# A change to a kernel

A Trainium2 kernel in raw Bass. Each change is traced through the code before it is run; then its result is given, and at the end why.

## The inputs

From the reference program:

~~~python
kernel_name = 'mk_adj_resnorm_d1_adj_r2_5f6a17'
_drawn_inputs = setup_inputs
def setup_inputs(seed: int=0):
    np.random.seed(seed)
    _w = jnp.asarray
    def _rec_inputs():
        import jax
        import jax.numpy as jnp
        _gk = jax.random.key(seed)
        x = -9.806e-05 + 1 * jax.random.normal(jax.random.fold_in(_gk, 1), (2048, 128), jnp.float32)
        _a = jax.random.bernoulli(jax.random.fold_in(_gk, 2), 0.00195312, (2048, 2048))
        _a = jnp.logical_or(_a, jnp.swapaxes(_a, -1, -2))
        _a = jnp.logical_or(_a, jnp.eye(2048, dtype=bool))
        _af = _a.astype(jnp.float32)
        _af = _af * jax.random.uniform(jax.random.fold_in(_gk, 3), (2048, 2048), jnp.float32, 0.05, 1)
        adj = _af
        return (x, adj)
    x, adj = _rec_inputs()
    def _L0_gnn_setup():
        import jax, jax.numpy as jnp
        import numpy as np
        N_NODE = 2048
        N_FEA_IN = 128
        N_FEA_OUT = 128
        key = jax.random.key(seed)
        k_x, k_a, k_w, k_att = jax.random.split(key, 4)
        stdv_w = 1.0 / np.sqrt(N_FEA_OUT)
        stdv_a = 1.0 / np.sqrt(2 * N_FEA_OUT)
        X = jax.random.normal(k_x, (N_NODE, N_FEA_IN), dtype=jnp.float32)
        A = jax.random.uniform(k_a, (N_NODE, N_NODE), dtype=jnp.float32)
        W = jax.random.uniform(k_w, (N_FEA_IN, N_FEA_OUT), minval=-stdv_w, maxval=stdv_w, dtype=jnp.float32)
        a = jax.random.uniform(k_att, (1, 2 * N_FEA_OUT), minval=-stdv_a, maxval=stdv_a, dtype=jnp.float32)
        return {'X': X, 'A': A, 'W': W, 'a': a}
    _L0_gnn_all = _L0_gnn_setup()
    _L0_gnn_in = {k: v for k, v in _L0_gnn_all.items() if k in ('W', 'a')}
    del _L0_gnn_all
    return {'x': x, 'adj': adj, 'L0_gnn_W': _L0_gnn_in['W'], 'L0_gnn_a': _L0_gnn_in['a']}
def setup_inputs(seed=0):
    import zlib
    import numpy as np
    out = dict(_drawn_inputs(seed))
    spreads = {}
    factors = {}
    for name, (base, spread) in spreads.items():
        noise = np.random.default_rng([zlib.crc32(name.encode()), seed]).standard_normal(out[name].shape)
        drawn = base * np.exp(spread * noise) if base else spread * noise
        out[name] = jnp.asarray(drawn.astype(out[name].dtype))
    for name, factor in factors.items():
        out[name] = (out[name] * factor).astype(out[name].dtype)
    return out
~~~

## The kernel

This version passes the check below. Parts that the changes do not touch are left out, as marked.

~~~python
import concourse.bass as bass
from concourse import mybir
from contextlib import ExitStack
import numpy as np
P = 128
W = 512
FEAT = 128
SLOPE = 0.01
EPS = 1e-5
TINY = 1e-18
# ... lines 11 to 18 stand in the diff
def constants():
    q = np.arange(P)
    b = (q % 32) // NB
    cols = [np.where(b == 0, 1.0, SLOPE), np.where(b == 0, q % NB, -(q % NB)), 1.0 - b, -1.0 * b]
    rows = np.concatenate([np.arange(NB) + NB - 1.0, np.arange(NS) * 1.0])
    cst = np.concatenate([np.stack(cols, 1), np.broadcast_to(rows, (P, rows.size))], 1).astype(np.float32)
    before = (q[:, None] < q[None, :]).astype(np.float32)
    ids = np.stack(np.broadcast_arrays(np.arange(NB)[None, :], q[:, None]), 2).astype(np.float32)
    return cst, before, ids
def graph_attention_layernorm(nc, xT, x, adjT, w, wT, a2, cst, before, ids, out):
    F32 = mybir.dt.float32
    F16 = mybir.dt.float16
    BF16 = mybir.dt.bfloat16
# ... lines 32 to 35 left out
    AX = mybir.AxisListType
    N = NODES
    NC = N // W
    NP2 = NB // 2
    H = N // 2
    NG = 3
    ctx = ExitStack()
    with ctx:
        def sb(name, shape, dt=F32):
            return ctx.enter_context(nc.sbuf_tensor(name, shape, dt))
        def sem(name):
            return ctx.enter_context(nc.semaphore(name))
        def dram(name, shape, dt=F32):
            return nc.dram_tensor(name, shape, dt, kind="Internal").ap()
        Ahi = sb("Ahi", [P, NB, N], F16)
        Alo = sb("Alo", [P, NB, N], F16)
        stage = sb("stage", [P, NG * H])
        rrow = sb("rrow", [P, N])
        crow = sb("crow", [P, N])
        D = sb("D", [P, 2, NS, P], F16)
        xws = sb("xws", [P, N])
        tmp = sb("tmp", [P, N])
        wgt = sb("wgt", [P, N], F16)
        sums = sb("sums", [P, N], F16)
        E = sb("E", [P, 2, NB, R], F16)
        rcol = sb("rcol", [P, NB])
        ccol = sb("ccol", [P, NB])
        rs = sb("rs", [P, NB])
        cs = sb("cs", [P, NB])
        rank = sb("rank", [P, 2, NB])
        ranku = sb("ranku", [P, NB], U32)
        rest = sb("rest", [P, NB])
# ... lines 68 to 74 stand in the diff
        xwp = sb("xwp", [P, 2, FEAT])
        ends = sb("ends", [P, 2, NB])
        sc = sb("sc", [P, 8])
        t16 = sb("t16", [P, 4, NB])
        eexp = sb("eexp", [P, 2, NB])
        steps = sb("steps", [P, 2, NS])
        lohi = sb("lohi", [P, 2, NB], I32)
        jk = sb("jk", [P, NS], I32)
        mask = sb("mask", [P, NB])
        epst = sb("epst", [P, 2])
        stats = sb("stats", [P, NB, 6])
        mv = sb("mv", [P, NB, 2])
        rstd = sb("rstd", [P, NB])
        cj = sb("cj", [P, 2])
        z16 = sb("z16", [P, P], F16)
        xTs = tmp
        wTs = stage[:, N:N + FEAT]
        ws = stage[:, N + FEAT:N + 2 * FEAT]
        wa = stage[:, N + 2 * FEAT:N + 4 * FEAT].rearrange("p (i q) -> p i q", i=2)
        vals = xws[:, 0:5 * NB].bitcast(BF16).rearrange("p (i b v) -> p i b v", i=2, v=5)
        sorted5 = xws[:, 128:128 + 10 * NB].rearrange("p (i b v) -> p i b v", i=2, v=5)
        tie = xws[:, 384:384 + 3 * P // 2].bitcast(BF16).rearrange("p (i q) -> p i q", i=3)
        tri = xws[:, 640:640 + P]
        idt = xws[:, 768:768 + 2 * NB].rearrange("p (b v) -> p b v", v=2)
        flags = [D[:, :, :, :].rearrange("p a s j -> p (a s j)")[:, i * N:(i + 1) * N].bitcast(BF16) for i in range(3)]
        ramp16 = wgt
        st = [stage[:, g * H:(g + 1) * H] for g in range(NG)]
        q_t = [crow[:, 0:W], crow[:, W:2 * W]]
        lz_t = [crow[:, 2 * W:3 * W], crow[:, 3 * W:4 * W]]
        L_t = [stage[:, 0:W], stage[:, W:2 * W]]
        att = [stage[:, (2 + i) * W:(3 + i) * W] for i in range(4)]
        BT = rrow
        Bn = crow
        Bs = xws
        B16 = D[:, :, 0:NB, :]
        HT = rrow
        xs = stage[:, 0:N]
# ... lines 112 to 125 stand in the diff
            bt_sb b_t b_sb b_out b_in0 b_in1 bhi_done blo_done ht ht_sb h_t x_in var std y_ready stored""".split()
        S = {n: sem(n) for n in names}
        block = ctx.enter_context(nc.Block())
        def wait_lo(engine, n):
# ... lines 130 to 140 stand in the diff
            sp.dma_start(a2s[:, :], a2).then_inc(S["in_w"], 16)
            sp.dma_start(xTs[:, :], xT).then_inc(S["in_x"], 16)
            sp.dma_start(ws[:, :], w).then_inc(S["in_x"], 16)
            sp.dma_start(tri[:, :], before).then_inc(S["in_c"], 16)
            sp.dma_start(idt[:, :, :], ids).then_inc(S["in_c"], 16)
            sp.dma_start(cstt[:, :], cst).then_inc(S["in_c"], 16)
            sp.wait_ge(S["xw_sb"], 1)
            sp.dma_start(d_xw.rearrange("(b p) f -> p b f", p=P), stage[:, 0:N].rearrange("p (b f) -> p b f", b=NB)
                         ).then_inc(S["xw_out"], 16)
            sp.wait_ge(S["perm_r"], 1)
            sp.dma_start(d_rs, rs[:, :]).then_inc(S["rs_out"], 16)
# ... lines 152 to 161 stand in the diff
            for g in range(2):
                sp.dma_start(Bs[:, g * N // 2:(g + 1) * N // 2].rearrange("p (b f) -> p b f", b=NB // 2),
                             d_b.rearrange("(b p) f -> p b f", p=P)[:, g * NB // 2:(g + 1) * NB // 2, :]).then_inc(S[f"b_in{g}"], 16)
            for c in range(NC):
                sp.wait_ge(S["y_ready"], c + 1)
                sp.dma_start(out.rearrange("(b p) f -> p b f", p=P)[:, 4 * c:4 * c + 4, :],
                             y[:, 4 * c:4 * c + 4, :]).then_inc(S["stored"], 16)
            sp.wait_ge(S["stored"], 16 * NC)
        @block.gpsimd
        def _(pool):
            nc.gpsimd.memset(ident[:, :], 1.0).then_inc(S["const"], 1)
            nc.gpsimd.memset(epst[:, 0:1], EPS).then_inc(S["const"], 1)
            nc.gpsimd.memset(epst[:, 1:2], TINY).then_inc(S["const"], 1)
            nc.gpsimd.memset(E[:, :, :, :], 0.0).then_inc(S["e_zero"], 1)
            pool.wait_ge(S["const"], 3)
            nc.gpsimd.affine_select(out=ident[:, :], in_=ident[:, :], compare_op=ALU.is_equal, fill=0.0, base=0,
                                    pattern=[[-1, P]], channel_multiplier=1).then_inc(S["const"], 1)
# ... lines 179 to 184 stand in the diff
            def fetch(n):
                b, h = divmod(n, 2)
                if n >= NG:
                    wait_lo(pool, n - NG)
                nc.gpsimd.indirect_dma_start(
                    out=st[n % NG], out_offset=None, in_=rows,
                    in_offset=bass.IndirectOffsetOnAxis(ap=perm[:, 0, h, b:b + 1], axis=0)).then_inc(S[f"g{n % NG}"], 16)
            for n in range(NG):
# ... lines 193 to 210 stand in the diff
                    for c in range(NC):
                        t = (J0 + u) * NC + c
                        if c == 0:
                            if not first:
                                pool.wait_ge(S["q_ready"], t - NC)
                            nc.gpsimd.tensor_copy(cj[:, u:u + 1], cs[:, bass.ds(J0 + u, 1)]).then_inc(S["cj_ready"], 1)
                            pool.wait_ge(S["cj_ready"], J0 + u + 1)
                        if not (first and u == 0 and c < 2):
                            pool.wait_ge(S["lz_ready"], t - 1)
                        nc.gpsimd.tensor_tensor(q_t[c % 2], rrow[:, c * W:(c + 1) * W],
                                                cj[:, u:u + 1].to_broadcast([P, W]), ALU.add).then_inc(S["q_ready"], 1)
            pair(0, True)
            with pool.Fori(1, NP2) as p:
                pair(2 * p, False)
            for b in range(NB):
                if b % 4 == 0:
                    pool.wait_ge(S["b_sb"], b // 4 + 1)
                nc.gpsimd.indirect_dma_start(
                    out=d_b, out_offset=bass.IndirectOffsetOnAxis(ap=ranku[:, b:b + 1], axis=0),
                    in_=Bn[:, b * FEAT:(b + 1) * FEAT], in_offset=None).then_inc(S["b_out"], 16)
        def transpose_back(pe, c):
            pe.wait_ge(S["ht_sb"], c + 1)
            for b in range(4 * c, 4 * c + 4):
                mm = nc.tensor.transpose(num[c][:, (b % 4) * P:(b % 4 + 1) * P], HT[:, b * P:(b + 1) * P], ident[:, :])
            mm.then_inc(S["h_t"], 1)
        @block.tensor
        def _(pe):
            pe.wait_ge(S["in_w"], 32)
            nc.tensor.matmul(bt[0][:, 0:2], wTs[:, :], a2s[:, :], start=True, stop=True).then_inc(S["p_wa"], 1)
            pe.wait_ge(S["in_x"], 32)
            pe.wait_ge(S["wa_sb"], 1)
            pe.wait_ge(S["const"], 4)
            for i in (1, 0):
                if i == 0:
                    pe.wait_ge(S["r_even"], 2)
                    pe.wait_ge(S["r_odd"], 2)
                for c in range(NC):
# ... lines 248 to 250 left out
                for b in range(NB):
                    if i and b % 4 == 0:
                        h, c = divmod(b // 4, 2)
                        pe.wait_ge(S["r_odd"] if c else S["r_even"], h + 1)
                    mm = nc.tensor.transpose(bt[2 + i][:, 32 * b:32 * b + 32], (rrow if i else crow)[0:32, b * P:(b + 1) * P],
                                             ident[0:32, 0:32])
                mm.then_inc(S["p_col"], 1)
            for b in range(NB):
                mm = nc.tensor.matmul(num[b // 4][:, (b % 4) * P:(b % 4 + 1) * P], xTs[:, b * P:(b + 1) * P], ws[:, :],
                                      start=True, stop=True)
            mm.then_inc(S["p_xw"], 1)
            def sort_step(i, step):
                f = i * 2 * NB + step
                fl = flags[f % 3]
# ... lines 265 to 271 stand in the diff
                                              start=(b == 0 and kb == 0), stop=(b == NB - 1), skip_group_check=True)
                    else:
                        mm = nc.tensor.matmul(bt[1][:, 5 * kb:5 * kb + 5], fl[:, kb * P:(kb + 1) * P], vals[:, i, b, :],
                                              start=(b == 0 and kb == 0), stop=(b == NB - 1), skip_group_check=True)
                if step < NB:
                    mm = nc.tensor.matmul(bt[0][:, b:b + 1], tie[:, f % 3, :], onesb[:, :], start=False, stop=(b == NB - 1),
                                          skip_group_check=True)
                mm.then_inc(S["flags_used"], 1)
            pe.wait_ge(S["const"], 5)
            for step in range(2 * NB):
                sort_step(0, step)
            pe.wait_ge(S["xw_sb"], 1)
# ... lines 284 to 292 stand in the diff
                wait_lo(pe, n)
                for c in (2 * h, 2 * h + 1):
# ... lines 295 to 301 stand in the diff
                    pe.wait_ge(S["xwp_ready"], J + 1)
# ... lines 303 to 316 stand in the diff
                        else:
                            pe.wait_ge(S["att_ready"], t - NC + 1)
                        nc.tensor.matmul(num[c], wgt[0:R, bass.ds(J * P, P)], sums[0:R, c * W:(c + 1) * W],
                                         start=True, stop=False, skip_group_check=True)
                        with pe.Fori(lo, hi1) as k:
                            slot = J + (NB - 1) - k
                            for i, (d, a) in enumerate(((0, Ahi), (0, Alo), (1, Ahi))):
                                nc.tensor.matmul(num[c], D[:, d, bass.ds(slot, 1), :], a[:, bass.ds(k, 1), c * W:(c + 1) * W],
                                                 start=False, stop=(i == 2), skip_group_check=True)
                        nc.tensor.matmul(num[c][:, 0:1], z16[:, :], z16[:, 0:1], start=False, stop=True,
                                         skip_group_check=True).then_inc(S["num_ready"], 1)
                        if not (first and u == 0 and c < LAG):
                            pu, pc = divmod(u * NC + c - LAG, NC)
# ... lines 330 to 334 left out
            def transpose_b(c):
                pe.wait_ge(S["bt_sb"], c + 1)
                for b in range(4 * c, 4 * c + 4):
                    mm = nc.tensor.transpose(num[c][:, (b % 4) * P:(b % 4 + 1) * P], BT[:, b * P:(b + 1) * P], ident[:, :])
                mm.then_inc(S["b_t"], 1)
            for c in range(NC - LAG, NC):
                add_bt(NB - 1, 1, c, False, True)
                transpose_b(c - 1)
            transpose_b(NC - 1)
            for c in range(NC):
                for k in range(NB):
                    if c == 0 and k % (NB // 2) == 0:
                        pe.wait_ge(S["blo_done"], k // (NB // 2) + 1)
                    for i, (d, a) in enumerate(((0, Ahi), (0, Alo), (1, Ahi))):
                        mm = nc.tensor.matmul(bt[c], B16[:, d, k, :], a[:, k, c * W:(c + 1) * W],
                                              start=(k == 0 and i == 0), stop=(k == NB - 1 and i == 2))
                mm.then_inc(S["ht"], 1)
                if c:
                    transpose_back(pe, c - 1)
            transpose_back(pe, NC - 1)
        @block.scalar
        def _(act):
            nc.scalar.preload_act_table_set("natural_log_exp_and_others")
            for c in (0, 2):
                act.wait_ge(S["p_row"], c + 1)
                nc.scalar.copy(rrow[:, c * W:(c + 1) * W], num[c]).then_inc(S["r_even"], 1)
            act.wait_ge(S["p_row"], 2 * NC)
            nc.scalar.copy(crow[:, :], ps[:, 0:4, :].rearrange("p c w -> p (c w)")).then_inc(S["row_c"], 1)
            act.wait_ge(S["p_xw"], 1)
            nc.scalar.copy(stage[:, 0:N], ps[:, 0:4, :].rearrange("p c w -> p (c w)")).then_inc(S["xw_sb"], 1)
            act.wait_ge(S["m_ready"], 1)
            nc.scalar.activation(eexp[:, 0, :], rs[:, :], ACT.Exp, bias=sc[:, 0:1]).then_inc(S["e_exp"], 1)
            nc.scalar.activation(eexp[:, 1, :], rs[:, :], ACT.Exp, bias=sc[:, 1:2], scale=SLOPE).then_inc(S["e_exp"], 1)
            for n in range(2 * NB):
# ... lines 369 to 388 stand in the diff
                act.wait_ge(S["sub_done"], t + 1)
                nc.scalar.activation(L_t[c % 2], L_t[c % 2], ACT.Exp, bias=sc[:, 4:5]).then_inc(S["exp_done"], 1)
            def pair(J0, first):
                for u in range(2):
                    J = J0 + u
                    for c in range(NC):
                        t = J * NC + c
                        if c == 0:
                            if not first:
                                act.wait_ge(S["bt_added"], (J - 1) * NC)
                            nc.scalar.copy(xwp[:, u, :], xws[:, bass.ds(J * FEAT, FEAT)]).then_inc(S["xwp_ready"], 1)
                        act.wait_ge(S["num_ready"], t + 1)
                        if not (first and u == 0 and c < 2):
                            act.wait_ge(S["att_ready"], t - 1)
                        nc.scalar.activation(L_t[c % 2], num[c], ACT.Square, scale=1.0 / 256).then_inc(S["sq_done"], 1)
                        act.wait_ge(S["sq_done"], t + 1)
                        nc.scalar.activation(L_t[c % 2], L_t[c % 2], ACT.Ln, bias=epst[:, 1:2]).then_inc(S["ln_done"], 1)
# ... lines 406 to 410 left out
            exp_of(NB * NC - 1, 1)
            def b_out(c):
                act.wait_ge(S["b_t"], c + 1)
                nc.scalar.activation(Bn[:, c * W:(c + 1) * W], num[c], ACT.Identity).then_inc(S["b_sb"], 1)
            for c in range(NC):
                act.wait_ge(S["bt_added"], (NB - 1) * NC + c + 1)
                nc.scalar.activation(BT[:, c * W:(c + 1) * W], bt[c], ACT.Identity).then_inc(S["bt_sb"], 1)
                if c:
                    b_out(c - 1)
            b_out(NC - 1)
            for g in range(2):
                act.wait_ge(S[f"b_in{g}"], 16)
                nc.scalar.copy(B16[:, 0, g * NB // 2:(g + 1) * NB // 2, :].rearrange("p b f -> p (b f)"),
                               Bs[:, g * N // 2:(g + 1) * N // 2]).then_inc(S["bhi_done"], 1)
            for c in range(NC):
                act.wait_ge(S["ht"], c + 1)
                nc.scalar.copy(HT[:, c * W:(c + 1) * W], bt[c]).then_inc(S["ht_sb"], 1)
            for c in range(NC):
                act.wait_ge(S["var"], c + 1)
                nc.scalar.activation(rstd[:, 4 * c:4 * c + 4], mv[:, 4 * c:4 * c + 4, 1], ACT.Sqrt, bias=epst[:, 0:1]
                                     ).then_inc(S["std"], 1)
        @block.vector
        def _(dve):
            chain = [0]
            def link(ins):
                chain[0] += 1
                ins.then_inc(S["v"], 1)
                dve.wait_ge(S["v"], chain[0])
            V = nc.vector
            dve.wait_ge(S["p_wa"], 1)
            V.tensor_copy(wa[:, :, :], bt[0][:, 0:2].unsqueeze(2).to_broadcast([P, 2, P])).then_inc(S["wa_sb"], 1)
            for c in (1, 3):
                dve.wait_ge(S["p_row"], c + 1)
                V.tensor_copy(rrow[:, c * W:(c + 1) * W], num[c]).then_inc(S["r_odd"], 1)
            dve.wait_ge(S["in_c"], 48)
            link(V.memset(z16[:, :], 0.0))
            def values(i, col):
                link(V.tensor_copy(vals[:, i, :, 0:2], idt[:, :, :]))
                link(V.tensor_copy(vals[:, i, :, 2], col[:, :]))
                link(V.tensor_tensor(rest[:, :], col[:, :], vals[:, i, :, 2], ALU.subtract))
# ... lines 451 to 472 stand in the diff
                    link(V.tensor_copy(ranku[:, :], bt[0][:, 0:NB]))
                V.tensor_copy(rank[:, i, :], bt[0][:, 0:NB]).then_inc(S["ranked_sb"], 1)
                dve.wait_ge(S["ranked_sb"], i + 1)
            def fetch_places(i, out_col, done):
                dve.wait_ge(S["flags_used"], (i + 1) * 2 * NB)
                s5 = sorted5[:, i, :, :]
                V.tensor_copy(s5.rearrange("p b v -> p (b v)"), bt[1][:, 0:5 * NB]).then_inc(S["placed"], 1)
                dve.wait_ge(S["placed"], i + 1)
                link(V.scalar_tensor_tensor(rest[:, :], s5[:, :, 0], float(P), s5[:, :, 1], ALU.mult, ALU.add))
                V.tensor_scalar(perm[:, i, 0, :], rest[:, :], 2.0, None, ALU.mult)
                V.tensor_scalar(perm[:, i, 1, :], rest[:, :], 2.0, 1.0, ALU.mult, ALU.add)
                link(V.tensor_copy(perm[:, i, 2, :], rest[:, :]))
                link(V.tensor_tensor(rest[:, :], s5[:, :, 3], s5[:, :, 4], ALU.add))
                V.tensor_tensor(out_col[:, :], rest[:, :], s5[:, :, 2], ALU.add).then_inc(S[done], 1)
                dve.wait_ge(S[done], 1)
            dve.wait_ge(S["p_col"], 1)
            V.tensor_copy(rcol[:, :], bt[3][:, 0:W:W // NB]).then_inc(S["rcol_sb"], 1)
            dve.wait_ge(S["rcol_sb"], 1)
            dve.wait_ge(S["r_even"], 2)
            dve.wait_ge(S["r_odd"], 2)
            dve.wait_ge(S["ramp"], 1)
            values(0, rcol)
# ... lines 495 to 501 stand in the diff
            V.tensor_scalar(sc[:, 1:2], sc[:, 7:8], -SLOPE, None, ALU.mult).then_inc(S["m_ready"], 1)
            dve.wait_ge(S["row_c"], 1)
            dve.wait_ge(S["p_col"], 2)
            V.tensor_copy(ccol[:, :], bt[2][:, 0:W:W // NB]).then_inc(S["ccol_sb"], 1)
            dve.wait_ge(S["ccol_sb"], 1)
            values(1, ccol)
            dve.wait_ge(S["e_exp"], 2)
            dve.wait_ge(S["e_zero"], 1)
            Ef = [E[:, d, :, :].rearrange("p b r -> p (b r)") for d in range(2)]
            for d in range(2):
                for g in range(3):
                    for br in range(2):
                        o = 32 * g + NB * br
                        dst = Ef[d][:, o:o + (R + 1) * (NB - 1) + 1:R + 1]
                        if d == 0:
                            i = V.tensor_copy(dst, eexp[:, br, :])
                        else:
                            i = V.tensor_tensor(dst, eexp[:, br, :], Ef[0][:, o:o + (R + 1) * (NB - 1) + 1:R + 1], ALU.subtract)
                i.then_inc(S["e_ready"], 1)
# ... lines 521 to 527 stand in the diff
                link(V.scalar_tensor_tensor(sc[:, 3:4], sc[:, 2:3], SLOPE, sc[:, 2:3], ALU.mult, ALU.max))
                link(V.tensor_scalar(sc[:, 4:5], sc[:, 3:4], -1.0, None, ALU.mult))
                link(V.tensor_scalar(sc[:, 5:6], sc[:, 3:4], -1.0, DSCALE, ALU.mult, ALU.add))
                link(V.scalar_tensor_tensor(sc[:, 6:7], ends[:, 0, 0:1], cstt[:, 0:1], sc[:, 5:6], ALU.mult, ALU.add))
                jk3 = tmp[:, 0:NB * NB].rearrange("p (j k) -> p j k", j=NB)
                for o, (re, ce, op) in enumerate(((rmin, cmin, ALU.is_gt), (rmax, cmax, ALU.is_le))):
                    link(V.tensor_tensor(jk3, ce.unsqueeze(2).to_broadcast([P, NB, NB]), re.unsqueeze(1).to_broadcast([P, NB, NB]), ALU.add))
                    link(V.tensor_scalar(jk3, jk3, 0.0, None, op))
                    link(V.tensor_reduce(t16[:, o, :], jk3, AX.X, ALU.add))
                lo, hi = t16[:, 0, :], t16[:, 1, :]
                link(V.tensor_scalar(lo, lo, float(NB - 1), None, ALU.min))
                link(V.tensor_scalar(hi, hi, -1.0, float(NB - 1), ALU.mult, ALU.add))
# ... lines 540 to 545 stand in the diff
                link(V.tensor_tensor(s3, t16[:, 2, :].unsqueeze(1).to_broadcast([P, NS, NB]),
                                     ramp.unsqueeze(2).to_broadcast([P, NS, NB]), ALU.is_lt))
                link(V.tensor_reduce(steps[:, 0, :], s3, AX.X, ALU.add))
                link(V.tensor_scalar(steps[:, 0, :], steps[:, 0, :], float(NB - 1), None, ALU.min))
                link(V.tensor_tensor(steps[:, 1, :], steps[:, 0, :], ramp, ALU.subtract))
                link(V.tensor_scalar(steps[:, 1, :], steps[:, 1, :], float(NB - 1), 0.0, ALU.add, ALU.max))
                link(V.tensor_scalar(steps[:, 1, :], steps[:, 1, :], float(NB - 1), None, ALU.min))
                link(V.tensor_scalar(jk[:, :], steps[:, 0, :], float(P), None, ALU.mult))
# ... lines 554 to 609 stand in the diff
                                ALU.subtract).then_inc(S["sums_sb"], 1)
            def att_of(t, c, first):
                dve.wait_ge(S["exp_done"], t + 1)
                if not first:
                    dve.wait_ge(S["bt_added"], t - NC + 1)
                V.scalar_tensor_tensor(att[c], num[c], 1.0 / 256, L_t[c % 2], ALU.mult, ALU.mult).then_inc(S["att_ready"], 1)
            def pair(J0, first):
                for u in range(2):
                    J = J0 + u
                    for c in range(NC):
                        t = J * NC + c
                        dve.wait_ge(S["q_ready"], t + 1)
                        if not (first and u == 0 and c < 2):
                            dve.wait_ge(S["sub_done"], t - 1)
                        V.scalar_tensor_tensor(lz_t[c % 2], q_t[c % 2], SLOPE, q_t[c % 2], ALU.mult, ALU.max).then_inc(S["lz_ready"], 1)
                        dve.wait_ge(S["lz_ready"], t + 1)
                        dve.wait_ge(S["ln_done"], t + 1)
                        V.tensor_tensor(L_t[c % 2], lz_t[c % 2], L_t[c % 2], ALU.subtract).then_inc(S["sub_done"], 1)
                        if not (first and u == 0 and c == 0):
                            att_of(t - 1, (c - 1) % NC, first and (u == 0 or c == 0))
# ... lines 630 to 632 left out
            att_of(NB * NC - 1, NC - 1, False)
            for g in range(2):
                dve.wait_ge(S["bhi_done"], g + 1)
                gb = slice(g * NB // 2, (g + 1) * NB // 2)
                V.tensor_tensor(B16[:, 1, gb, :].rearrange("p b f -> p (b f)"), Bs[:, g * N // 2:(g + 1) * N // 2],
                                B16[:, 0, gb, :].rearrange("p b f -> p (b f)"), ALU.subtract).then_inc(S["blo_done"], 1)
            dve.wait_ge(S["x_in"], 16)
            dve.wait_ge(S["b_out"], 16 * NB)
            for c in range(NC):
# ... lines 642 to 644 left out
                link(V.tensor_tensor(yc, xs[:, c * W:(c + 1) * W], num[c], ALU.add))
# ... lines 646 to 653 left out
                for b in blocks:
                    i = V.tensor_scalar(y[:, b, :], y[:, b, :], mv[:, b, 0:1], rstd[:, b:b + 1], ALU.subtract, ALU.mult)
                i.then_inc(S["y_ready"], 1)
def kernel(x, adj, L0_gnn_W, L0_gnn_a):
# ... lines 658 to 660 left out
    cst, before, ids = constants()
    arrays = {
# ... lines 663 to 667 left out
        "a2": np.ascontiguousarray(a.reshape(2, FEAT).T),
# ... lines 669 to 678 left out
~~~

## The check

Each version is built for the chip and then run in the instruction-level simulator with its race detector on. The run must end, and the outputs must be finite and agree with the reference within bounds. A version can fail by a data race, a semaphore race, a deadlock, NaN or inf, wrong values, a read of memory that it has not written, or a refusal by the build. The simulator fills memory that was never written with NaN and refuses most reads of bytes that still belong to an earlier tile. The race detector takes semaphore waits and drains, with what follows from them, as order. Queue order serves between TensorE's matmuls and transposes, except in the row-tile case below; on another engine it does not order a compute instruction's write after an earlier compute instruction's read, whatever the distance. It also counts as data races, when nothing orders them, two engines on one PSUM bank and 32-partition quadrant, reads included; two matmuls from different row tiles of one tiling mode into one bank and quadrant; and two Pool instructions in which different Q7 cores both read or both write the same 16 partitions, the cores being counted from each operand's start partition. A wait on an engine's compute instruction covers its earlier compute instructions. Most reads of SBUF or PSUM bytes last written under another tensor's name are refused, padding included.

## Change 1, to the kernel above

~~~diff
--- before.py
+++ after.py
@@ -11,8 +11,8 @@
 NODES = 2048
 NB = NODES // P
 NS = 2 * NB - 1
-BATCH = ((0, NB), (NB, NS))
-STAIR = 24
+BATCH = tuple((s, min(s + NB // 2, NS)) for s in range(0, NS, NB // 2))
+STAIR = NB + 3
 LOS = 4
 R = 96
 DSCALE = 8 * float(np.log(2.0))
@@ -68,7 +68,6 @@
         perm = sb("perm", [P, 2, 3, NB], U32)
         onesb = sb("onesb", [P, 1], BF16)
         rslot = sb("rslot", [P, NS])
-        csT = sb("csT", [NB, P])
         cstt = sb("cstt", [P, 4 + NB + NS])
         ident = sb("ident", [P, P])
         a2s = sb("a2s", [P, 2])
@@ -112,14 +111,13 @@
         y = crow[:, :].rearrange("p (b f) -> p b f", b=NB)
         d_xw = dram("d_xw", [N, FEAT])
         d_rs = dram("d_rs", [P, NB])
-        d_cs = dram("d_cs", [NB, P])
         d_b = dram("d_b", [N, FEAT])
         ps = ctx.enter_context(nc.psum_tensor("ps", [P, 8, W], F32))
         num = [ps[:, c, :] for c in range(NC)]
         bt = [ps[:, NC + c, :] for c in range(NC)]
         names = """in_w in_x in_c p_wa wa_sb p_row p_col r_even r_odd row_c rcol_sb ccol_sb p_xw xw_sb xw_out const
-            ramp vals0 vals1 flags flags_used tied ranked ranked_sb placed found perm_r perm_c rs_out cs_t cs_sb cs_out
-            ends_in crow_in
+            ramp vals0 vals1 flags flags_used tied ranked ranked_sb placed found perm_r perm_c rs_out
+            flags_pool ends_in crow_t crow_sb slots_ready mask_ready
             g0 g1 g2 hi_done lo_dve lo_pool e_zero e_ready p_sums sums_hi sums_sb m_ready e_exp v jk_ready d_z d_lz d_exp d_hi d_lo
             w_exp w_m w_hi w_lo xws_in
             cj_ready num_ready q_ready lz_ready sq_done ln_done sub_done exp_done att_ready bt_added xwp_ready
@@ -130,11 +128,35 @@
             engine.wait_ge(S["lo_dve"], n + 1 - (n + 1) // LOS)
             if n + 1 >= LOS:
                 engine.wait_ge(S["lo_pool"], (n + 1) // LOS)
+        def batch(i):
+            s0, s1 = BATCH[i]
+            o = (i % 2) * (N // 2)
+            return (tmp[:, o:o + (s1 - s0) * P], [D[:, d, s0:s1, :].rearrange("p s j -> p (s j)") for d in range(2)], s1)
+        def on_pool(i, step):
+            return (i * 2 * NB + step) % 3 == 2 and step >= NB
+        def pool_flags(i, step):
+            return sum(on_pool(*divmod(f, 2 * NB)) for f in range(i * 2 * NB + step))
         def c_steps(n):
             if n < NB // 2:
                 return range(2 * n, 2 * n + 2)
             n -= 1
             return range(2 * n, 2 * n + 2) if NB // 2 <= n < NB else range(0)
+        def make_flags(engine, E_, i, row, col, step, done):
+            f = i * 2 * NB + step
+            fl = flags[f % 3]
+            b = step % NB
+            if f >= 3:
+                engine.wait_ge(S["flags_used"], f - 2)
+            if step < NB:
+                v = col[:, b:b + 1]
+                m = (b + 1) * P
+                E_.tensor_scalar(fl[:, 0:m], row[:, 0:m], v, None, ALU.is_lt)
+                if m < N:
+                    E_.tensor_scalar(fl[:, m:N], row[:, m:N], v, None, ALU.is_le)
+                E_.scalar_tensor_tensor(tie[:, f % 3, :], row[:, b * P:m], v, tri[:, :], ALU.is_equal, ALU.mult
+                                        ).then_inc(S[done], 1)
+            else:
+                E_.tensor_scalar(fl[:, :], ramp16[:, :], rank[:, i, b:b + 1], None, ALU.is_equal).then_inc(S[done], 1)
         @block.sync
         def _(sp):
             sp.dma_start(wTs[:, :], wT).then_inc(S["in_w"], 16)
@@ -152,10 +174,6 @@
             sp.wait_ge(S["rs_out"], 16)
             sp.dma_start(ends[:, 0, :], d_rs[0:1, :].to_broadcast([P, NB])).then_inc(S["ends_in"], 16)
             sp.dma_start(ends[:, 1, :], d_rs[P - 1:P, :].to_broadcast([P, NB])).then_inc(S["ends_in"], 16)
-            sp.wait_ge(S["cs_sb"], 1)
-            sp.dma_start(d_cs, csT[:, :]).then_inc(S["cs_out"], 16)
-            sp.wait_ge(S["cs_out"], 16)
-            sp.dma_start(crow[:, :], d_cs.rearrange("b p -> (b p)").unsqueeze(0).to_broadcast([P, N])).then_inc(S["crow_in"], 16)
             sp.wait_ge(S["bt_added"], NB * NC)
             sp.dma_start(xs.rearrange("p (b f) -> p b f", b=NB), x.rearrange("(b p) f -> p b f", p=P)).then_inc(S["x_in"], 16)
             sp.wait_ge(S["b_out"], 16 * NB)
@@ -179,6 +197,17 @@
             nc.gpsimd.iota(ramp16[:, :], pattern=[[1, N]], base=0, channel_multiplier=0,
                            allow_small_or_imprecise_dtypes=True).then_inc(S["ramp"], 1)
             nc.gpsimd.memset(onesb[:, :], 1.0).then_inc(S["const"], 1)
+            pool.wait_ge(S["const"], 5)
+            pool.wait_ge(S["ramp"], 1)
+            pool.wait_ge(S["in_c"], 48)
+            pool.wait_ge(S["rcol_sb"], 1)
+            pool.wait_ge(S["r_even"], 2)
+            pool.wait_ge(S["r_odd"], 2)
+            for step in range(2 * NB):
+                if step == NB:
+                    pool.wait_ge(S["ranked_sb"], 1)
+                if on_pool(0, step):
+                    make_flags(pool, nc.gpsimd, 0, rrow, rcol, step, "flags_pool")
             pool.wait_ge(S["perm_r"], 1)
             pool.wait_ge(S["xw_out"], 16)
             rows = adjT.rearrange("k (h i) -> (k h) i", h=2)
@@ -193,18 +222,31 @@
                 fetch(n)
             for n in range(2 * NB):
                 b, h = divmod(n, 2)
+                if n == NB // 2 + 1:
+                    pool.wait_ge(S["ranked_sb"], 2)
+                for step in c_steps(n):
+                    if on_pool(1, step):
+                        make_flags(pool, nc.gpsimd, 1, crow, ccol, step, "flags_pool")
                 if n % LOS == LOS - 1:
                     pool.wait_ge(S["hi_done"], n + 1)
                     nc.gpsimd.tensor_tensor(Alo[:, b, h * H:(h + 1) * H], st[n % NG], Ahi[:, b, h * H:(h + 1) * H],
                                             ALU.subtract).then_inc(S["lo_pool"], 1)
                 if n + NG < 2 * NB:
                     fetch(n + NG)
-            pool.wait_ge(S["perm_c"], 1)
-            for b in range(NB):
-                nc.gpsimd.indirect_dma_start(
-                    out=xws[:, b * FEAT:(b + 1) * FEAT], out_offset=None, in_=d_xw,
-                    in_offset=bass.IndirectOffsetOnAxis(ap=perm[:, 1, 2, b:b + 1], axis=0)).then_inc(S["xws_in"], 16)
-            pool.wait_ge(S["w_exp"], 1)
+                if n == STAIR + 1:
+                    pool.wait_ge(S["mask_ready"], 1)
+                    pool.wait_ge(S["w_exp"], 1)
+                    w3 = tmp[0:R, :].rearrange("p (b j) -> p b j", b=NB)
+                    nc.gpsimd.tensor_tensor(w3, w3, mask[0:R, :].unsqueeze(2).to_broadcast([R, NB, P]), ALU.mult
+                                            ).then_inc(S["w_m"], 1)
+                if n == STAIR + 2:
+                    pool.wait_ge(S["w_hi"], 1)
+                    nc.gpsimd.tensor_tensor(wgt[64:R, :], tmp[64:R, :], wgt[64:R, :], ALU.subtract).then_inc(S["w_lo"], 1)
+                if STAIR + 3 <= n < STAIR + 11:
+                    for b in range(2 * (n - STAIR - 3), 2 * (n - STAIR - 2)):
+                        nc.gpsimd.indirect_dma_start(
+                            out=xws[:, b * FEAT:(b + 1) * FEAT], out_offset=None, in_=d_xw,
+                            in_offset=bass.IndirectOffsetOnAxis(ap=perm[:, 1, 2, b:b + 1], axis=0)).then_inc(S["xws_in"], 16)
             pool.wait_ge(S["d_z"], NS)
             def pair(J0, first):
                 for u in range(2):
@@ -265,7 +307,10 @@
                 b = step % NB
                 if i and b == 0:
                     pe.wait_ge(S["ranked_sb"] if step < NB else S["placed"], 1)
-                pe.wait_ge(S["flags"], f + 1)
+                if on_pool(i, step):
+                    pe.wait_ge(S["flags_pool"], pool_flags(i, step) + 1)
+                else:
+                    pe.wait_ge(S["flags"], f + 1 - pool_flags(i, step))
                 for kb in range(NB):
                     if step < NB:
                         mm = nc.tensor.matmul(bt[0][:, kb:kb + 1], fl[:, kb * P:(kb + 1) * P], onesb[:, :],
@@ -284,9 +329,12 @@
             for n in range(2 * NB):
                 for step in c_steps(n):
                     sort_step(1, step)
-                if n == NB + 3:
+                if n == NB + 2:
                     pe.wait_ge(S["perm_c"], 1)
-                    nc.tensor.transpose(bt[2][0:NB, 0:P], cs[:, :], ident[:, :]).then_inc(S["cs_t"], 1)
+                    for b in range(NB):
+                        mm = nc.tensor.matmul(bt[b // 4][:, (b % 4) * P:(b % 4 + 1) * P], cs[:, b:b + 1].to_broadcast([P, P]),
+                                              ident[:, :], start=True, stop=True)
+                    mm.then_inc(S["crow_t"], 1)
                 if n == 0:
                     pe.wait_ge(S["e_ready"], 2)
                 b, h = divmod(n, 2)
@@ -295,7 +343,8 @@
                     for i, (e, a) in enumerate(((0, Ahi), (0, Alo), (1, Ahi))):
                         mm = nc.tensor.matmul(ps[0:R, c, :], E[:, e, b, :], a[:, b, c * W:(c + 1) * W],
                                               start=(b == 0 and i == 0), stop=(b == NB - 1 and i == 2))
-            mm.then_inc(S["p_sums"], 1)
+                if b == NB - 1:
+                    mm.then_inc(S["p_sums"], 1)
             def add_bt(J, u, c, first, last):
                 t = J * NC + c
                 if c == 0:
@@ -303,14 +352,21 @@
                 pe.wait_ge(S["att_ready"], t + 1)
                 nc.tensor.matmul(bt[c], xwp[:, u, :], att[c], start=first, stop=last).then_inc(S["bt_added"], 1)
             pe.wait_ge(S["w_lo"], 1)
-            pe.wait_ge(S["d_lo"], 2)
+            pe.wait_ge(S["d_lo"], len(BATCH))
             LAG = 3
+            def ends_of(J):
+                return (pe.value_load(lohi[0:1, 0, bass.ds(J, 1)], min_val=0, max_val=NB - 1),
+                        pe.value_load(lohi[0:1, 1, bass.ds(J, 1)], min_val=1, max_val=NB))
             def pair(J0, first, last):
                 for u in range(2):
                     J = J0 + u
-                    lo = pe.value_load(lohi[0:1, 0, bass.ds(J, 1)], min_val=0, max_val=NB - 1)
-                    hi1 = pe.value_load(lohi[0:1, 1, bass.ds(J, 1)], min_val=1, max_val=NB)
+                    if u == 0:
+                        lo, hi1 = ends_of(J)
+                    else:
+                        lo, hi1 = lo_next, hi1_next
                     for c in range(NC):
+                        if u == 0 and c == NC - 1:
+                            lo_next, hi1_next = ends_of(J + 1)
                         t = J * NC + c
                         if first and u == 0:
                             pe.wait_ge(S["sums_sb"], c + 1)
@@ -369,20 +425,37 @@
                 b, h = divmod(n, 2)
                 act.wait_ge(S[f"g{n % NG}"], 16 * (n // NG + 1))
                 nc.scalar.copy(Ahi[:, b, h * H:(h + 1) * H], st[n % NG]).then_inc(S["hi_done"], 1)
-                if n in (STAIR + 3, STAIR + 5):
-                    i = (n - STAIR - 3) // 2
-                    s0, s1 = BATCH[i]
-                    m = (s1 - s0) * P
-                    act.wait_ge(S["d_lz"], i + 1)
-                    nc.scalar.activation(tmp[:, 0:m], tmp[:, 0:m], ACT.Exp, bias=sc[:, 5:6]).then_inc(S["d_exp"], 1)
-                    act.wait_ge(S["d_exp"], i + 1)
-                    nc.scalar.copy(D[:, 0, s0:s1, :].rearrange("p s j -> p (s j)"), tmp[:, 0:m]).then_inc(S["d_hi"], 1)
-            act.wait_ge(S["d_lo"], 2)
-            nc.scalar.activation(tmp[0:R, :], crow[0:R, :], ACT.Exp, bias=sc[0:R, 6:7], scale=cstt[0:R, 0:1]).then_inc(S["w_exp"], 1)
-            act.wait_ge(S["w_m"], 1)
-            nc.scalar.copy(wgt[0:R, :], tmp[0:R, :]).then_inc(S["w_hi"], 1)
-            act.wait_ge(S["p_sums"], 1)
+                if n == NB + 2:
+                    act.wait_ge(S["crow_t"], 1)
+                    nc.scalar.copy(crow[:, :], ps[:, 4:8, :].rearrange("p c w -> p (c w)")).then_inc(S["crow_sb"], 1)
+                if n == STAIR + 1:
+                    act.wait_ge(S["slots_ready"], 1)
+                    nc.scalar.activation(tmp[0:R, :], crow[0:R, :], ACT.Exp, bias=sc[0:R, 6:7], scale=cstt[0:R, 0:1]
+                                         ).then_inc(S["w_exp"], 1)
+                    jc = nc.values_load_multi_w_load_instructions(
+                        jk[0:1, :], engines=[mybir.EngineType.Activation], min_val=0, max_val=(NB - 1) * P,
+                        skip_runtime_bounds_check_because="a multiple of 128 below N")[1]
+                if n == STAIR + 2:
+                    act.wait_ge(S["w_m"], 1)
+                    nc.scalar.copy(wgt[0:R, :], tmp[0:R, :]).then_inc(S["w_hi"], 1)
+                for i in range(len(BATCH)):
+                    z, (hi16, _), s1 = batch(i)
+                    if n == STAIR + 3 + 2 * i:
+                        if i == 0:
+                            act.wait_ge(S["w_lo"], 1)
+                        if i >= 2:
+                            act.wait_ge(S["d_lo"], i - 1)
+                        for s in range(BATCH[i][0], s1):
+                            o = (s - BATCH[i][0]) * P
+                            nc.scalar.activation(z[:, o:o + P], crow[:, bass.ds(jc[s], P)], ACT.Identity, bias=rslot[:, s:s + 1]
+                                                 ).then_inc(S["d_z"], 1)
+                    if n == STAIR + 4 + 2 * i:
+                        act.wait_ge(S["d_lz"], i + 1)
+                        nc.scalar.activation(z, z, ACT.Exp, bias=sc[:, 5:6]).then_inc(S["d_exp"], 1)
+                        act.wait_ge(S["d_exp"], i + 1)
+                        nc.scalar.copy(hi16, z).then_inc(S["d_hi"], 1)
             for c in range(NC):
+                act.wait_ge(S["p_sums"], c // 2 + 1)
                 nc.scalar.copy(sums[0:R, c * W:(c + 1) * W], ps[0:R, c, :]).then_inc(S["sums_hi"], 1)
             act.wait_ge(S["xws_in"], 16 * NB)
             def exp_of(t, c):
@@ -451,22 +524,6 @@
                 link(V.tensor_copy(vals[:, i, :, 3], rest[:, :]))
                 link(V.tensor_tensor(rest[:, :], rest[:, :], vals[:, i, :, 3], ALU.subtract))
                 link(V.tensor_copy(vals[:, i, :, 4], rest[:, :]))
-            def sort_step(i, row, col, step):
-                f = i * 2 * NB + step
-                fl = flags[f % 3]
-                b = step % NB
-                if f >= 3:
-                    dve.wait_ge(S["flags_used"], f - 2)
-                if step < NB:
-                    v = col[:, b:b + 1]
-                    m = (b + 1) * P
-                    V.tensor_scalar(fl[:, 0:m], row[:, 0:m], v, None, ALU.is_lt)
-                    if m < N:
-                        V.tensor_scalar(fl[:, m:N], row[:, m:N], v, None, ALU.is_le)
-                    V.scalar_tensor_tensor(tie[:, f % 3, :], row[:, b * P:m], v, tri[:, :], ALU.is_equal, ALU.mult
-                                           ).then_inc(S["flags"], 1)
-                else:
-                    V.tensor_scalar(fl[:, :], ramp16[:, :], rank[:, i, b:b + 1], None, ALU.is_equal).then_inc(S["flags"], 1)
             def fetch_ranks(i):
                 dve.wait_ge(S["flags_used"], i * 2 * NB + NB)
                 if i == 0:
@@ -495,7 +552,8 @@
             for step in range(2 * NB):
                 if step == NB:
                     fetch_ranks(0)
-                sort_step(0, rrow, rcol, step)
+                if not on_pool(0, step):
+                    make_flags(dve, V, 0, rrow, rcol, step, "flags")
             fetch_places(0, rs, "perm_r")
             link(V.tensor_reduce(sc[:, 7:8], rrow[:, :], AX.X, ALU.max))
             link(V.tensor_scalar(sc[:, 0:1], sc[:, 7:8], -1.0, None, ALU.mult))
@@ -521,7 +579,7 @@
                 dve.wait_ge(S["e_ready"], d + 1)
             def staircase():
                 dve.wait_ge(S["ends_in"], 32)
-                dve.wait_ge(S["crow_in"], 16)
+                dve.wait_ge(S["crow_sb"], 1)
                 rmax, rmin = ends[:, 0, :], ends[:, 1, :]
                 cmax, cmin = crow[:, 0:N:P], crow[:, P - 1:N:P]
                 link(V.tensor_tensor(sc[:, 2:3], ends[:, 0, 0:1], crow[:, 0:1], ALU.add))
@@ -540,6 +598,12 @@
                 link(V.tensor_tensor(hi, hi, lo, ALU.max))
                 link(V.tensor_copy(lohi[:, 0, :], lo))
                 link(V.tensor_scalar(lohi[:, 1, :], hi, 1.0, None, ALU.add))
+                link(V.tensor_scalar(t16[:, 2, :], lo, cstt[:, 2:3], None, ALU.mult))
+                link(V.scalar_tensor_tensor(t16[:, 2, :], hi, cstt[:, 3:4], t16[:, 2, :], ALU.mult, ALU.add))
+                V.tensor_scalar(mask[:, :], t16[:, 2, :], cstt[:, 1:2], None, ALU.is_gt).then_inc(S["mask_ready"], 1)
+                dve.wait_ge(S["mask_ready"], 1)
+            def staircase_slots():
+                lo = t16[:, 0, :]
                 link(V.tensor_tensor(t16[:, 2, :], cstt[:, 4:4 + NB], lo, ALU.subtract))
                 s3 = tmp[:, 0:NS * NB].rearrange("p (s j) -> p s j", s=NS)
                 ramp = cstt[:, 4 + NB:4 + NB + NS]
@@ -554,56 +618,37 @@
                 link(V.tensor_tensor(s3, steps[:, 1, :].unsqueeze(2).to_broadcast([P, NS, NB]),
                                      ramp[:, 0:NB].unsqueeze(1).to_broadcast([P, NS, NB]), ALU.is_equal))
                 link(V.tensor_tensor(s3, s3, rs[:, :].unsqueeze(1).to_broadcast([P, NS, NB]), ALU.mult))
-                link(V.tensor_reduce(rslot[:, :], s3, AX.X, ALU.add))
-                link(V.tensor_scalar(t16[:, 2, :], lo, cstt[:, 2:3], None, ALU.mult))
-                link(V.scalar_tensor_tensor(t16[:, 2, :], hi, cstt[:, 3:4], t16[:, 2, :], ALU.mult, ALU.add))
-                link(V.tensor_scalar(mask[:, :], t16[:, 2, :], cstt[:, 1:2], None, ALU.is_gt))
-            def den_exponents(i, jc):
-                s0, s1 = BATCH[i]
-                m = (s1 - s0) * P
-                for s in range(s0, s1):
-                    V.tensor_scalar(tmp[:, (s - s0) * P:(s - s0 + 1) * P], crow[:, bass.ds(jc[s], P)], rslot[:, s:s + 1], None,
-                                    ALU.add).then_inc(S["d_z"], 1)
+                V.tensor_reduce(rslot[:, :], s3, AX.X, ALU.add).then_inc(S["slots_ready"], 1)
+            def leaky_relu(i):
+                z, _, s1 = batch(i)
                 dve.wait_ge(S["d_z"], s1)
-                V.scalar_tensor_tensor(tmp[:, 0:m], tmp[:, 0:m], SLOPE, tmp[:, 0:m], ALU.mult, ALU.max).then_inc(S["d_lz"], 1)
+                V.scalar_tensor_tensor(z, z, SLOPE, z, ALU.mult, ALU.max).then_inc(S["d_lz"], 1)
             def den_lo(i):
-                s0, s1 = BATCH[i]
+                z, (hi16, lo16), _ = batch(i)
                 dve.wait_ge(S["d_hi"], i + 1)
-                V.tensor_tensor(D[:, 1, s0:s1, :].rearrange("p s j -> p (s j)"), tmp[:, 0:(s1 - s0) * P],
-                                D[:, 0, s0:s1, :].rearrange("p s j -> p (s j)"), ALU.subtract).then_inc(S["d_lo"], 1)
-                dve.wait_ge(S["d_lo"], i + 1)
+                V.tensor_tensor(lo16, z, hi16, ALU.subtract).then_inc(S["d_lo"], 1)
             for n in range(2 * NB):
                 if n == NB // 2:
                     fetch_ranks(1)
                 for step in c_steps(n):
-                    sort_step(1, crow, ccol, step)
-                if n == NB + 2:
+                    if not on_pool(1, step):
+                        make_flags(dve, V, 1, crow, ccol, step, "flags")
+                if n == NB + 1:
                     fetch_places(1, cs, "perm_c")
-                if n == NB + 4:
-                    dve.wait_ge(S["cs_t"], 1)
-                    V.tensor_copy(csT[:, :], bt[2][0:NB, 0:P]).then_inc(S["cs_sb"], 1)
                 if n == STAIR:
                     staircase()
-                    jc = nc.values_load_multi_w_load_instructions(
-                        jk[0:1, :], engines=[mybir.EngineType.DVE], min_val=0, max_val=(NB - 1) * P,
-                        skip_runtime_bounds_check_because="a multiple of 128 below N")[1]
-                if n == STAIR + 2:
-                    den_exponents(0, jc)
-                if n == STAIR + 4:
-                    den_lo(0)
-                    den_exponents(1, jc)
-                if n == STAIR + 6:
-                    den_lo(1)
+                if n == STAIR + 1:
+                    staircase_slots()
+                for i in range(len(BATCH)):
+                    if n == STAIR + 4 + 2 * i:
+                        leaky_relu(i)
+                    if n == STAIR + 6 + 2 * i:
+                        den_lo(i)
                 if n % LOS < LOS - 1:
                     b, h = divmod(n, 2)
                     dve.wait_ge(S["hi_done"], n + 1)
                     V.tensor_tensor(Alo[:, b, h * H:(h + 1) * H], st[n % NG], Ahi[:, b, h * H:(h + 1) * H],
                                     ALU.subtract).then_inc(S["lo_dve"], 1)
-            dve.wait_ge(S["w_exp"], 1)
-            w3 = tmp[0:R, :].rearrange("p (b j) -> p b j", b=NB)
-            V.tensor_tensor(w3, w3, mask[0:R, :].unsqueeze(2).to_broadcast([R, NB, P]), ALU.mult).then_inc(S["w_m"], 1)
-            dve.wait_ge(S["w_hi"], 1)
-            V.tensor_tensor(wgt[64:R, :], tmp[64:R, :], wgt[64:R, :], ALU.subtract).then_inc(S["w_lo"], 1)
             for c in range(NC):
                 dve.wait_ge(S["sums_hi"], c + 1)
                 V.tensor_tensor(sums[32:64, c * W:(c + 1) * W], ps[32:64, c, :], sums[32:64, c * W:(c + 1) * W],
~~~

### Trace

1. The hunks, in order.
- `BATCH` becomes (0,8),(8,16),(16,24),(24,31); `STAIR` = 19.
- `csT` and `d_cs` are dropped; semaphores `flags_pool crow_t crow_sb slots_ready mask_ready` are added.
- New helpers: `batch` (halves of `tmp`), `on_pool`, `pool_flags`, shared `make_flags`.
- SP loses the DRAM trip of `cs` with its waits `cs_sb`, `cs_out`.
- Pool takes some flag steps, `w_m`, `w_lo` and in-loop `xws` gathers; its waits `perm_c` and trailing `w_exp` go.
- PE splits the flags wait, broadcasts `cs` into banks 4-7, increments `p_sums` twice, waits `d_lo` 4 and loads `lo_next` early.
- ACT copies `crow` from banks 4-7, moves `w_exp` into its loop and takes `jc`, `d_z`; it waits `p_sums` per pair of banks.
- DVE skips Pool's steps, splits `staircase`, and moves `fetch_places(1)` to n=17.

2. Flag counts. `on_pool` holds for f%3==2 and step ≥ 16: steps 17,20,23,26,29 for i=0, steps 18,21,24,27,30 for i=1. At f=17 PE waits `flags_pool` 1. At f=18 it waits `flags` 19−1=18, and DVE has made f=0..16 and 18, which is 18. At f=63 it waits 64−10=54, DVE's total. At f=62 it waits `flags_pool` 10. The counts agree.

3. Can two engines collide on `flags[2]`? Pool first writes it at f=17 after `flags_used` ≥ 15, so PE has finished f=14, DVE's last use. DVE takes it back at f=32 after `flags_used` ≥ 30, which covers Pool's f=29. Pool reads `rank[:, i]` after `ranked_sb` i+1 and `ramp16` after `ramp` 1. Only the `is_equal` branch runs on Pool, with all operands in SBUF. The Trainium skill does not say whether Pool accepts that `tensor_scalar` form, so this stays open.

4. Can the second sort deadlock? `c_steps` gives steps 0-15 at n=0..7, none at n=8, and 16-31 at n=9..16. Pool at n=9 waits `ranked_sb` 2. DVE raises it at n=8 after `flags_used` 48, PE's step 15 at n=7, which needs only `wait_lo(6)`. Pool at n=10 (f=50) waits 48, already met. At n=13 (f=56) it waits 54, PE's step 21 at n=11, which needs chunk 10, fetched at Pool n=7. At n=16 (f=62) it waits 60, PE's step 27 at n=14. DVE at n=17 waits 64; PE does step 31 before `wait_lo(16)`. Every wait points backwards.

5. The `crow` broadcast. With `cs[:, b:b + 1].to_broadcast([P, P])` as lhsT and `ident` moving, out[m,j] = cs[j,b]. So `crow[m, 128b+j]` = cs[j,b], the order `"b p -> (b p)"` gave. Four matmuls share each bank, all `start=True, stop=True`; the Trainium skill (PSUM) states that such a start clears bits, not data, for its own bank only. The open sums in banks 0-3 are untouched. The last readers of banks 4-7 are DVE copies (`rank`, `s5`, `ccol`, `rcol`), each waited on before `perm_c`, which PE waits for. ACT overwrites `crow` after `crow_t`; the old readers, DVE's flag steps below 16 and PE's transposes up to `p_col` 2, precede `perm_c` too. The Trainium skill does not say whether a step-0 stationary operand is accepted: a second open point.

6. Progress at n=18..22. PE reaches n=18 after `wait_lo(17)`, which DVE supplies just after `fetch_places`. ACT copies chunk 18, then waits `crow_t`. DVE at n=19 waits `crow_sb`, at n=20 raises `slots_ready`, then waits `hi_done` 21; ACT issues that copy before its `slots_ready` wait. Pool at n=20 does `fetch(23)` (needs lo 20), then `mask_ready`, `w_exp`, `w_m`. ACT at n=21 raises `hi_done` 22 before waiting `w_m`, so Pool's `fetch(24)` passes, then `w_hi`, `w_lo`. ACT at n=22 waits `w_lo`. There is no cycle.

7. The life of `tmp`. DVE's last read of `s3` carries `slots_ready`, and ACT waits for it before writing `tmp[0:R]`. `sc[:, 6:7]` and `jk` are linked earlier on DVE. Pool multiplies after `w_exp` and `mask_ready`. ACT's write of `z` at n=22 follows its own read for `w_hi`; queue order would not serve, but `act.wait_ge(S["w_lo"], 1)` does, since Pool waited `w_hi`. `t16[:, 2, :]` is rewritten in `staircase_slots` only after `dve.wait_ge(S["mask_ready"], 1)`. `wgt` is overwritten at n=21, after all `ramp16` reads through `flags_used` 64.

8. Q7 cores. The `w_lo` subtract starts at partition 64, so core 0 is counted on partitions 64-79, where the `w3` multiply used core 4. The chain `w_m`, `w_hi`, `pool.wait_ge(S["w_hi"], 1)` orders them and covers Pool's earlier work. The next Pool compute, `Alo` at n=23, waits `hi_done` 24, which ACT issues after its `w_lo` wait. Both sides are held.

9. The batches. ACT writes `z` at n=22,24,26,28 and runs Exp at 23,25,27,29. DVE runs `leaky_relu` at 23,25,27,29 (`d_z` 8,16,24,31) and `den_lo` at 25,27,29,31. Batch 2 reuses `tmp[:, 0:1024]` after `d_lo` 1, raised at DVE n=25. Batch 3 writes `tmp[:, 1024:1920]` after `d_lo` 2, raised at n=27, which needs `d_hi` 2 from ACT n=25. `d_lo` ends at 4, matching `len(BATCH)`. All 31 slots of both planes of `D` are written, after the flags in `D` were consumed. The arithmetic is the old add, leaky ReLU and Exp.

10. The `xws` gathers run at n=22..29, b=0..15, giving `xws_in` 256. The dropped `perm_c` wait is replaced by `mask_ready` at n=20, which DVE raises after its own wait on `perm_c`. That also covers the aliases `vals`, `sorted5`, `tie`, `tri`, `idt`.

11. `p_sums` rises at n=30 (banks 0,1) and n=31 (banks 2,3); ACT waits 1,1,2,2. It can read bank 0 or 1 while PE writes 2 or 3, which are different banks. DVE reads bank c after `sums_hi` c+1.

12. The main loop. Pool overwrites `q_t` in `crow` after `d_z` 31, which covers ACT's last read; DVE's `lz_t` follows `q_ready`. `ends_of(J + 1)` reaches column 15 at J0=14, inside `lohi`, which is ordered by `d_lo`. ACT now holds 31 `jc` values, loaded after the `slots_ready` wait with one activation in between. The register budget and part of the loop driver lie outside the printed lines.

13. Weighing. No printed line leaves an unordered access, a miscounted wait or a cycle, and the `crow` layout is preserved. The riskiest new access is ACT's write of `z` into `tmp`, closed by the waits on `w_lo` and `d_lo` i−1. What remains is a possible refusal at build: the broadcast stationary operand, Pool's `is_equal`, or registers. None follows from the printed code, so the version is expected to pass.

Verdict before the run: it passes the check (chance of passing: 64 in 100).

### Result

The version failed with a data race.

~~~text
RaceCondition: Serialization hazard (Pool instruction with Q7 core 4 reading SBUF partitions 64-79 then Pool instruction with Q7 core 0 reading SBUF partitions 64-79): the earlier instruction completes at semaphore $135 >= 144 and engine Pool has only waited for $135 >= 128 when the current instruction issues; two Q7 cores both reading, or both writing, the same 16 SBUF partitions at the same time can corrupt data and hang the Pool engine (seen on trn2 hardware). Make the Pool engine wait for the earlier instruction's completion before it issues the current one.
Earlier instruction:
I-248 :  PL DMACopy out=[dt.float32@stage_set:[[3072, 128], [1, 1024]]] in=[dt.float32@adjT_set:[[1024, 4096], [1, 1024]], dt.uint32@perm_set+12:[[96, 128], [1, 1]], R[Pool_last_index_246]] queue=qPoolDynamic mode=Copy oob_is_err=True cce_op=AluOpType.bypass single_packet=False ant_dge_precooked=False  update:S[g0]+=16
Current instruction:
I-250 :  PL TensorTensor wait:S[w_hi]>=1 out=[dt.float16@wgt_set+131072:[[2048, 32], [1, 2048]]] in=[dt.float32@tmp_set+131072:[[2048, 32], [1, 2048]], dt.float16@wgt_set+131072:[[2048, 32], [1, 2048]]] op=AluOpType.subtract  update:S[w_lo]++1
~~~

## Trying a fix

Step 8 treated this subtract's core shift but held both sides only against Pool compute. The message's earlier instruction is a gather: `fetch(24)`, whose offset operand `perm` starts at partition 0, so core 4 reads 64-79. It completes at `g0` 144 = 16·9. The current instruction is the `w_lo` subtract, whose operands start at 64, so core 0 reads 64-79. `w_hi` follows ACT's chunk 21, hence only `g0` 128. `fetch(22)` and `fetch(23)` are unawaited too, and `fetch(25)` follows without a wait on `w_lo`. The change set this off by moving the subtract to Pool. A repair must separate it from gathers on both sides. Waits for the gathers' completion plus `w_lo` would drain the prefetch; DVE has no Q7 cores, so that one subtract belongs there. The `w3` multiply and the other printed Pool operands start at 0 and can stay.

~~~diff
--- before.py
+++ after.py
@@ -240,7 +240,4 @@
                     nc.gpsimd.tensor_tensor(w3, w3, mask[0:R, :].unsqueeze(2).to_broadcast([R, NB, P]), ALU.mult
                                             ).then_inc(S["w_m"], 1)
-                if n == STAIR + 2:
-                    pool.wait_ge(S["w_hi"], 1)
-                    nc.gpsimd.tensor_tensor(wgt[64:R, :], tmp[64:R, :], wgt[64:R, :], ALU.subtract).then_inc(S["w_lo"], 1)
                 if STAIR + 3 <= n < STAIR + 11:
                     for b in range(2 * (n - STAIR - 3), 2 * (n - STAIR - 2)):
@@ -640,4 +637,7 @@
                 if n == STAIR + 1:
                     staircase_slots()
+                if n == STAIR + 2:
+                    dve.wait_ge(S["w_hi"], 1)
+                    V.tensor_tensor(wgt[64:R, :], tmp[64:R, :], wgt[64:R, :], ALU.subtract).then_inc(S["w_lo"], 1)
                 for i in range(len(BATCH)):
                     if n == STAIR + 4 + 2 * i:
~~~

No printed Pool operand then starts at partition 64, so gathers and compute keep the same cores. DVE waits for `w_hi` at n=21; that needs `w_m` from Pool n=20, whose `fetch(23)` needs only chunk 20, so no cycle forms. `w_hi` also covers the multiply, and `w_lo` still rises once before ACT writes `z` at n=22. The remaining risk is a later fault that this one hid, in the new batches, the broadcast result or the early end loads. Chance of passing: 83 in 100.

The patched version passed the check.

The run confirms that the pair and any hazard it hid are gone from the check; the patched version was not run on a chip. The patch cures the fault: no printed Pool operand starts at partition 64, so gathers and compute keep the same Q7 cores. It gives up one part of the change, the move of the `w_lo` subtract to Pool; `w_m`, the flag steps and the `xws` gathers stay there. The printed lines show no other place to mend.

## Why change 1 failed

The rule comes from the check: two Pool instructions in which different Q7 cores both read, or both write, the same 16 partitions need a completion wait or an explicit drain between them, the cores being counted from each operand's start partition. An indirect DMA counts through its offset operand. Before the change this subtract ran on VectorE, and the printed Pool operands all started at partition 0, so each core met only its own partitions.

The message says that the pair can corrupt data and hang the Pool engine, as seen on trn2 hardware. The Trainium skill (GPSIMD Engine Reference) warns that Pool instructions are no barrier between cores; the effect of this version on a chip was not run.

The trace in hindsight. Step 8 went wrong. It saw that "core 0 is counted on partitions 64-79" but compared the subtract only with Pool's compute instructions and ended "Both sides are held." It assumed that the chain `w_m`, `w_hi` "covers Pool's earlier work". That chain reaches back to the multiply of n=20; `fetch(24)` is issued after it, at n=21, on the lines above the `STAIR + 1` and `STAIR + 2` blocks.

Step 6 even named `fetch(24)` just before `w_lo`, but tested only for deadlock. The printed `fetch` shows `ap=perm[:, 0, h, b:b + 1]`, an SBUF read over all partitions that completes on its own semaphore.

The later side was not closed either: `fetch(25)` at n=22 precedes the `Alo` subtract that step 8 called the next Pool compute. Step 13 carried the error on: its "No printed line leaves an unordered access" is false for the gathers beside the subtract. The open points of steps 3 and 5 did not stop the build, and the patched version passed with both forms in it.

To carry over. When a change puts Pool instructions near each other whose operands start at different partitions, list the Pool neighbours on both sides, including indirect DMAs that read an offset tile from SBUF. Where different Q7 cores would both read, or both write, the same 16 partitions, check that Pool's waits or an explicit drain before the later instruction cover the earlier one's completion, which for a DMA comes on its own semaphore.
